# A change to a kernel

A Trainium2 kernel in raw Bass. Each change is traced through the code before it is run; then its result is given, and at the end why.

## The inputs

From the reference program:

~~~python
kernel_name = 'mk_xattn_ffn_d2_seqx_r4_cd0e2e'
~~~

The reference program's inputs, by name, type and shape:

~~~text
x: float32 [16, 256, 256]
itok_S_0_31: int32 [256]
ctx_1024: float32 [16, 256, 256]
mask_1x1xSxS2_fk1: float32 [1, 1, 256, 256]
L0_ffn_w_red: float32 [256, 16]
L0_ffn_wg: float32 [8, 16]
L0_ffn_W1: float32 [8, 256, 512]
L0_ffn_b1: float32 [8, 512]
L0_ffn_W2: float32 [8, 512, 256]
L0_ffn_b2: float32 [8, 256]
L1_xattn_Wq: float32 [256, 256]
L1_xattn_bq: float32 [256]
L1_xattn_Wk: float32 [256, 256]
L1_xattn_bk: float32 [256]
L1_xattn_Wv: float32 [256, 256]
L1_xattn_bv: float32 [256]
L1_xattn_Wo: float32 [256, 256]
L1_xattn_bo: float32 [256]
L1_ffn_gate_w: float32 [1024, 256]
L1_ffn_up_w: float32 [1024, 256]
L1_ffn_down_w: float32 [256, 1024]
L1_ffn_s_in: float32 [1]
L1_ffn_s_in_down: float32 [1]
~~~

## The kernel

This version passes the check below. Parts that the changes do not touch are left out, as marked.

~~~python
from contextlib import ExitStack
import numpy as np
import concourse.bass as bass
from concourse import mybir
ALU = mybir.AluOpType
ACT = mybir.ActivationFunctionType
AX = mybir.AxisListType
F32 = mybir.dt.float32
BF16 = mybir.dt.bfloat16
F16 = mybir.dt.float16
I32 = mybir.dt.int32
I16 = mybir.dt.int16
# ... lines 13 to 24 left out
class Steps:
# ... lines 26 to 29 left out
    def leave(self, times):
        assert self.n - self.start == self.per, (self.n - self.start, self.per)
        self.n = self.start + self.per * times
        self.i = None
# ... lines 34 to 43 left out
def two_layers_kernel(nc, x, itok, ctxT, ctxO, mask, w_redT, wgT, W1, b1, W2, b2,
                      WqT, bq, WkT, bk, WvT, bv, bvc, WoT, bo, gate_w, up_w, down_w, s_in, s_in_down, out):
    NT, D = x.shape
    NB, S = ctxT.shape[1], ctxT.shape[3]
# ... lines 48 to 52 left out
    NTILE = NT // P
# ... lines 54 to 68 left out
    HD = D // NH
# ... lines 70 to 75 left out
    NXT = NTILE + 5
# ... lines 77 to 80 left out
    with es:
# ... lines 82 to 94 left out
        before = sb("before", [P, P])
# ... lines 96 to 103 left out
        epsc = sb("epsc", [P, 1])
        tscr = sb("tscr", [P, 1])
# ... lines 106 to 205 left out
        X2 = sb("X2", [P, NXT, D], F32, ec)
        st2 = sb("st2", [P, NXT, 6], F32, ec)
        mv2 = sb("mv2", [P, NXT, 2], F32, ec)
        sd2 = sb("sd2", [P, NXT], F32, ec)
        rs2 = sb("rs2", [P, NXT], F32, ec)
        nm2 = sb("nm2", [P, NXT], F32, ec)
# ... lines 212 to 274 left out
        s_v, s_p = sem("s_v"), sem("s_p")
# ... lines 276 to 291 left out
        s_cx = [sem(f"s_cx{k}") for k in range(NTILE // 4)]
        s_cst, s_csd = sem("s_cst"), sem("s_csd")
# ... lines 294 to 305 left out
        s_dst, s_dsd, s_xq, s_xqT, s_xqe, s_gm, s_um, s_sil, s_hq, s_hT, s_hTe, s_dn, s_y = [
            sem(n) for n in ("s_dst", "s_dsd", "s_xq", "s_xqT", "s_xqe", "s_gm", "s_um", "s_sil", "s_hq", "s_hT", "s_hTe",
                             "s_dn", "s_y")]
        s_h, s_gs, s_nm2, s_x4 = sem("s_h"), sem("s_gs"), sem("s_nm2"), sem("s_x4")
# ... lines 310 to 316 left out
        def _(sp):
# ... lines 318 to 362 left out
            with sp.Fori(0, NG2 // 2 - 1) as i:
# ... lines 364 to 372 left out
            for t in range(0, NTILE, 4):
# ... lines 374 to 378 left out
            with sp.Fori(0, NTILE // 4) as i:
# ... lines 380 to 383 left out
            for k in range(2):
                sp.wait_ge(s_out[k], 16 * (NTILE // 4) + 16)
        @block.gpsimd
        def _(pool):
# ... lines 388 to 401 left out
            pool.memset(epsc[:], EPS)
            pool.memset(tscr[:], 1.0)
# ... lines 404 to 442 left out
            with pool.Fori(0, NG2 // 2) as i:
# ... lines 444 to 453 left out
            pool.memset(mv2[:], 0.0)
            pool.memset(X2[:, 0:1, :], 0.0)
            pool.memset(X2[:, NTILE + 1:NXT, :], 0.0).then_inc(s_kbz, 1)
            pool.wait_ge(s_flag, 1)
            narrow = pool.value_load(flag[0:1, 0:1], min_val=0, max_val=1)
            with pool.If(narrow == 1):
# ... lines 460 to 466 left out
                def batch(b, p=None):
                    if p is not None:
                        pool.wait_ge(n_kv, p)
                        context(b + 3)
# ... lines 471 to 473 left out
                with pool.Fori(0, NB // 2 - 2) as i:
                    batch(i * 2 + 1, p=i + 2)
            with pool.Else():
                pool.sem_inc(s_cv, 1)
                with pool.Fori(0, NB) as b:
                    pool.wait_ge(s_cv, b + 1)
                    pool.tensor_copy(cb[:], ctxs[:, bass.ds(b, 1), :, 0:S].rearrange("p o c s -> p (o c) s")).then_inc(s_cb, 1)
                pool.wait_ge(s_cv, NB + 1)
            pool.wait_ge(s_wmx, 1)
            pool.partition_all_reduce(gmx[:, 3:6], gmx[:, 0:3], P, bass.bass_isa.ReduceOp.max).then_inc(s_war, 1)
            pool.drain().then_inc(s_cdone, 1)
        @block.scalar
        def _(act):
            act.wait_ge(s_const, N_CONST)
            act.activation(tscr[:], epsc[:], ACT.Sqrt)
            act.wait_ge(s_pe0, 2)
            act.activation(rnorm[:, 0, :], bank[7][:, 0:E2], ACT.Sqrt).then_inc(s_sq0, 1)
            act.wait_ge(s_gw, 1)
            for c in range(DC):
                ins = act.copy(ctxs[:, 0:NB, c, S:S + E2], gwp[:, c, 0:E2].unsqueeze(1).broadcast_to([P, NB, E2]))
            ins.then_inc(s_gwc, 1)
            for b in range(2):
                act.wait_ge(s_ge1, b + 1)
                act.copy(gexT[:, b, :], bank[4 + b]).then_inc(s_get, 1)
            def evacuate(g):
                for p in range(count1(g) // 2):
                    act.wait_ge(s_t, g * 2 + (p + 1))
                    for z in range(2):
                        ins = act.copy(xz[g % 2][:, 2 * p:2 * p + 2, z, :, z * PU:(z + 1) * PU],
                                       bank[p][:].rearrange("p (u c t) -> p u c t", u=2, c=DC)[..., z * PU:(z + 1) * PU])
                    ins.then_inc(s_xt, 1)
            def deviations(g, k):
                act.wait_ge(s_st[k], g + 1)
                var = row[g % 3][:, :, C_MR + 1] if k else mv[:, g % 3, :, 1]
                act.activation(var, var, ACT.Sqrt, bias=epsc[:, 0:1]).then_inc(s_sd[k], 1)
            def normalised(g):
                act.wait_ge(s_nmr, g + 1)
                for u in range(count1(g)):
                    ins = act.activation(xn0[:, u, :], xg[g % NXG][:, u, :], ACT.Identity, bias=nmr[:, g % 2, u:u + 1],
                                         scale=rs[:, g % 2, u:u + 1])
                    if u % 2:
                        ins.then_inc(s_xn, 1)
            deviations(0, 0)
            normalised(0)
            deviations(1, 0)
            evacuate(0)
            normalised(1)
            for g in range(NG):
                if g + 1 < NG:
                    evacuate(g + 1)
                if g + 2 < NG:
                    deviations(g + 2, 0)
                    normalised(g + 2)
                deviations(g, 1)
            act.wait_ge(s_ziv, 1)
            for e in range(1, E2, 2):
                r = act.value_load(zi[0:1, e:e + 1], min_val=0, max_val=E2 * R2)
                act.dma_start(rows_d[bass.ds(r, P), :], zeros[:]).then_inc(s_zd, 16)
            act.activation(tscr[:], tscr[:], ACT.Gelu)
            def scores_rows(g, h):
                act.wait_ge(s_dl, g + 1)
                act.activation(th[:], dl[:], ACT.Tanh, scale=0.5).then_inc(s_th, 1)
                for p in range(2):
                    act.wait_ge(s_tb, g * 2 + (p + 1))
                    act.copy(xt[h][:, 2 * p:2 * p + 2].rearrange("p u c t -> p (u c t)"), bank[p][:]).then_inc(s_xtb, 1)
            scores_rows(0, 0)
            with act.Fori(0, NG2 // 2) as i:
                for h in range(2):
                    g = i * 2 + h
                    def gelu(u):
                        act.wait_ge(s_hb, g * 4 + (u + 1))
                        act.activation(hid[:, u, :], hid[:, u, :], ACT.Gelu).then_inc(s_ge, 1)
                    def hidden_out(u):
                        act.wait_ge(s_ht, g * 4 + (u + 1))
                        act.copy(hidT[:, u % 2].rearrange("p c t -> p (c t)"), bank[4 + u % 2][:]).then_inc(s_hte, 1)
                    gelu(0)
                    gelu(1)
                    hidden_out(0)
                    gelu(2)
                    hidden_out(1)
                    gelu(3)
                    scores_rows(g + 1, 1 - h)
                    hidden_out(2)
                    hidden_out(3)
            act.wait_ge(s_x2, 4 * NG2)
# ... lines 559 to 567 stand in the diff
            act.wait_ge(s_add, 1)
            act.wait_ge(s_flag, 1)
            narrow = act.value_load(flag[0:1, 0:1], min_val=0, max_val=1)
            with act.If(narrow == 1):
                def rows_norm(bt):
                    act.wait_ge(n_ct, bt)
                    for q in range(2):
                        t = bt * 2 + (q + 1)
                        act.activation(xn3[:, q, :], X2[:, bass.ds(t, 1), :].rearrange("p o d -> p (o d)"), ACT.Identity,
                                       bias=nm2[:, bass.ds(t, 1)], scale=rs2[:, bass.ds(t, 1)]).then_inc(n_xn, 1)
                def rows_out(bt):
                    act.wait_ge(n_ct, bt + 1)
                    act.copy(xt3[:].rearrange("p c s -> p (c s)"), bank[6][:]).then_inc(n_xt, 1)
                def queries_out(bt, h):
                    act.wait_ge(n_q, bt + 1)
                    for c in range(DC):
                        ins = act.activation(nQT[h][:, c, :], bank[6][:, c * S:(c + 1) * S], ACT.Identity,
                                             bias=bq4[:, c:c + 1], scale=HD ** -0.5)
                    ins.then_inc(n_qe, 1)
                def values_out(b, q):
                    act.wait_ge(n_cT, b * 2 + (q + 1))
                    act.copy(ctxoT[:].rearrange("p c q -> p (c q)"), bank[0][:, 0:DC * P]).then_inc(n_cTe, 1)
                def exps(b, q):
                    for k in range(2):
                        act.wait_ge(n_sub, b * 4 + (2 * q + k + 1))
                        half = nS[q][:, HG * k:HG * k + HG, :]
                        ins = act.activation(half, half, ACT.Exp)
                    ins.then_inc(n_exp, 1)
                def probs_out(b, q):
                    act.wait_ge(n_pT, b * 2 + (q + 1))
                    act.copy(nPT[q][:], turned).then_inc(n_pTe, 1)
                def keys_out(p):
                    act.wait_ge(n_kv, p + 1)
                    act.wait_ge(n_kb, p * 2)
                    for c in range(DC):
                        ins = act.activation(nK[:, c], bank[1][:, c * 2 * KW:(c + 1) * 2 * KW].rearrange("p (b s) -> p b s", b=2),
                                             ACT.Identity, bias=bkS[:, c:c + 1])
                    ins.then_inc(n_kc, 1)
                def context_out(b, h, first=False):
                    if not first:
                        act.wait_ge(n_pv, b * 2 - 2)
                    V4 = bank[1][KW * h:KW * h + KW, D:2 * D].rearrange("p (n t w) -> p n t w", t=2, w=HD)
                    for t in range(2):
                        ins = act.copy(nVB[h][KW * t:KW * t + KW, :, VW * t:VW * t + HD], V4[:, :, t, :])
                    ins.then_inc(n_va, 1)
                def batch(b, h, first=False, second=False, p=None, last=False, end=False):
                    if not first:
                        probs_out(b - 1, 1)
                        values_out(b - 1, 0)
                    if not last and not end:
                        queries_out(b + 1, 1 - h)
                        if b is not NB - 2:
                            rows_norm(b + 2)
                    if not end:
                        exps(b, 0)
                    if not last and not end:
                        context_out(b + 1, 1 - h, first=first)
                    if not first:
                        values_out(b - 1, 1)
                    if not end:
                        probs_out(b, 0)
                    if not last and not end and b is not NB - 2:
                        rows_out(b + 2)
                    if p is not None:
                        keys_out(p)
                    if not end:
                        exps(b, 1)
                act.wait_ge(s_nm2, 1)
                rows_norm(0)
                act.wait_ge(n_kv, 1)
                for c in range(DC):
                    ins = act.activation(nK[:, c], bank[1][:, c * 2 * KW:(c + 1) * 2 * KW].rearrange("p (b s) -> p b s", b=2),
                                         ACT.Identity, bias=bkS[:, c:c + 1])
                ins.then_inc(n_kc, 1)
                rows_out(0)
                queries_out(0, 0)
                act.wait_ge(s_kbz, 3)
# ... lines 645 to 663 stand in the diff
                    for c in range(DC):
                        act.wait_ge(s_cq, b * DC + (c + 1))
                        act.activation(QT[:, c, :], bank[1 + c % 2][:, 0:S], ACT.Identity, bias=bq4[:, c:c + 1],
                                       scale=HD ** -0.5).then_inc(s_cqe, 1)
                    for j in range(2 * NC4):
                        act.wait_ge(s_sub, b * 8 + (j + 1))
                        act.activation(sm[:, j % 2], sm[:, j % 2], ACT.Exp).then_inc(s_exp, 1)
                        act.wait_ge(s_pT, b * 8 + (j + 1))
                        for k in range(2):
                            ins = act.copy(pt[:, 4 * k:4 * k + 4, :].rearrange("p k q -> p (k q)"), bank[5 + k][:])
                        ins.then_inc(s_pTe, 1)
                        if j % NC4 == NC4 - 1:
                            act.wait_ge(s_cT, b * 2 + (j // NC4 + 1))
                            act.copy(ctxoT[:].rearrange("p c q -> p (c q)"), bank[0][:, 0:DC * P]).then_inc(s_cTe, 1)
                act.wait_ge(s_fin, 2 * NB)
            act.drain().then_inc(s_cdone, 1)
            act.wait_ge(s_dst, 1)
            act.activation(sd2[:], mv2[:, :, 1], ACT.Sqrt, bias=epsc[:, 0:1]).then_inc(s_dsd, 1)
            act.activation(tscr[:], tscr[:], ACT.Silu)
            def rows_norm(g):
                for u in range(4):
                    t = g * 4 + (u + 1)
                    ins = act.activation(x4[:, u, :], X2[:, bass.ds(t, 1), :].rearrange("p o d -> p (o d)"), ACT.Identity,
                                         bias=nm2[:, bass.ds(t, 1)], scale=rs2[:, bass.ds(t, 1)])
                ins.then_inc(s_x4, 1)
                act.wait_ge(s_x4, g + 1)
                act.activation(absx, top(x4[:].rearrange("p u d -> p (u d)")), ACT.Abs).then_inc(s_ax, 1)
            def rows_half(g):
                act.wait_ge(s_vx, g + 1)
                act.mul(xf, top(x4[:].rearrange("p u d -> p (u d)")), ABOVE).then_inc(s_fx, 1)
            act.wait_ge(s_nm2, 3)
            rows_norm(0)
            for n in range(2):
                for k in range(2):
                    act.wait_ge(s_wT, 2 * n + k + 1)
                    ins = act.copy((gT, uT)[n][:, :, k * 512:(k + 1) * 512],
                                   bank[k][:].bitcast(BF16).rearrange("p (c o) -> p c o", c=DC))
                    ins.then_inc(s_wTe, 1)
            def x_out(g):
                act.wait_ge(s_xqT, g + 1)
                act.copy(xqT[:].rearrange("p u c t -> p (u c t)"), bank[0][:].bitcast(BF16)).then_inc(s_xqe, 1)
            def silu(t, u, first=False):
                for k in range(2):
                    act.wait_ge(s_gm, 2 * t + (k + 1))
                    if not first:
                        act.wait_ge(s_h, 2 * t + (k - 3))
                    act.activation(sil[:, u % 2, k * 512:(k + 1) * 512], bank[2 + k][:], ACT.Silu,
                                   scale=gmx[:, 8:9]).then_inc(s_sil, 1)
            def hidden_size(t, u):
                act.wait_ge(s_h, 2 * t + 2)
                act.activation(absh[:, u * FF:(u + 1) * FF], top(hh[u // 2][:, (u % 2) * FF:(u % 2 + 1) * FF]),
                               ACT.Abs).then_inc(s_ah, 1)
            def hidden_half(g, p):
                act.wait_ge(s_vh, g * 2 + (p + 1))
                act.mul(hf[p][:], top(wraw[:, p, :]), ABOVE).then_inc(s_fh, 1)
            act.wait_ge(s_gs, 1)
            rows_half(0)
            x_out(0)
            rows_norm(1)
            for u in range(4):
                silu(u, u, first=u < 2)
                if u:
                    hidden_size(u - 1, u - 1)
            hidden_size(3, 3)
            for t in range(DC):
                act.wait_ge(s_wT, 4 + t + 1)
                act.copy(dT[:, :, t * P:(t + 1) * P], bank[t][:].bitcast(BF16)
                         .rearrange("p (c o) -> p c o", c=FT)).then_inc(s_wTe, 1)
            def hidden_out(g, u):
                act.wait_ge(s_hT, g * 4 + (u + 1))
                act.copy(hqT[:, u % 2].rearrange("p c t -> p (c t)"), bank[(6, 0, 6, 6)[u]][:].bitcast(BF16)).then_inc(s_hTe, 1)
            def group(i, first=False, last=False):
                t = i * 4 + 4
                rows_half(i + 1)
                if not first:
                    hidden_out(i - 1, 2)
                hidden_half(i, 0)
                if not first:
                    hidden_out(i - 1, 3)
                x_out(i + 1)
                hidden_half(i, 1)
                silu(t, 0)
                silu(t + 1, 1)
                hidden_size(t, 0)
                silu(t + 2, 2)
                hidden_size(t + 1, 1)
                silu(t + 3, 3)
                hidden_size(t + 2, 2)
                hidden_size(t + 3, 3)
                if not last:
                    rows_norm(i + 2)
                hidden_out(i, 0)
                hidden_out(i, 1)
            NGR = NTILE // 4
            group(0, first=True)
            with act.Fori(0, NGR - 3) as i:
                group(i + 1)
            group(NGR - 2, last=True)
            for p in range(2):
                hidden_out(NGR - 2, 2 + p)
                hidden_half(NGR - 1, p)
            for u in range(4):
                hidden_out(NGR - 1, u)
        @block.tensor
        def _(pe):
            pe.wait_ge(s_const, 2)
            pe.wait_ge(s_dv0, 1)
            pe.matmul(bank[0][:, 0:E1], before[:], ohs[:, 0, :], start=True, stop=True)
            pe.matmul(bank[0][:, E1:2 * E1], before[:], ohs[:, 1, :], start=True, stop=False)
            pe.matmul(bank[0][:, E1:2 * E1], ones[:], ohs[:, 0, :], start=False, stop=True)
            for c in range(2):
                ins = pe.matmul(bank[1][0:E1, 0:1], ohs[:, c, :], ones[:, 0:1], start=c == 0, stop=c == 1)
            ins.then_inc(s_pe0, 1)
            pe.wait_ge(s_cen, 1)
# ... lines 778 to 858 left out
            with pe.Fori(0, NG2 // 2) as i:
# ... lines 860 to 909 left out
            with pe.If(narrow == 1):
# ... lines 911 to 937 left out
                def score(b, h, q, first=False):
# ... lines 939 to 946 left out
                    for c in range(DC):
                        for k in range(4):
                            w = slice(32 * k, 32 * k + 32)
# ... lines 950 to 985 left out
                def batch(b, h, first=False, p=None, last=False, end=False):
                    if not first:
                        probs_in(b - 1, 1, last=end)
                        project_turn(b - 1, 0)
                    if not last and not end:
                        queries(b + 1)
                    if not first:
                        project(b - 1, 0)
                    if not end:
                        score(b, h, 1, first=first)
                    if not first:
                        weigh(b - 1, 1 - h, 1)
                    if not end:
                        probs_in(b, 0)
                    if not first:
                        project_turn(b - 1, 1)
                    if not last and not end and b is not NB - 2:
                        rows_in(b + 2)
                    if p is not None:
                        keys_values(p)
                    if not first:
                        project(b - 1, 1)
                    if not last and not end:
                        score(b + 1, 1 - h, 0)
                    if not end:
                        weigh(b, h, 0, first=first)
# ... lines 1012 to 1019 left out
                batch(0, 0, first=True, p=1)
                with pe.Fori(0, NB // 2 - 2) as i:
                    batch(i * 2 + 1, 1)
                    batch(i * 2 + 2, 0, p=i + 2)
                batch(NB - 3, 1)
                batch(NB - 2, 0)
                batch(NB - 1, 1, last=True)
                batch(NB, 0, end=True)
                pe.wait_ge(n_fin, 2 * NB + 1)
            with pe.Else():
                with pe.Fori(0, NB) as b:
# ... lines 1031 to 1170 left out
            NGR = NTILE // 4
# ... lines 1172 to 1174 left out
            with pe.Fori(0, NGR - 2) as k:
# ... lines 1176 to 1186 left out
        def _(v):
# ... lines 1188 to 1380 left out
                st.link(v.scalar_tensor_tensor(niF[:, 1, :], R[:, :, C_ID], -1.0, niF[:, 1, :], ALU.add, ALU.add))
                v.tensor_copy(niU[:, h, :], niF[:, 1, :])
                v.wait_ge(s_th, g + 1)
                ts(num[:], th[:], 1.0, None, ALU.add)
                st.link(ts(den[:], th[:], -1.0, 1.0, ALU.mult, ALU.add))
                st.link(v.reciprocal(den[:], den[:]))
                st.link(tt(num[:], num[:], den[:], ALU.mult))
                st.link(red(sco[:, 0, :], num[:], AX.X, ALU.add))
                st.link(v.reciprocal(sco[:, 1 + h, :], sco[:, 0, :]))
                v.sem_inc(s_idle, 1)
            next_rows(0, 0, 0)
            next_scores(0, 0)
            with v.Fori(0, NG2 // 2) as i:
                st.enter(i, 2 * 8)
                for h in range(2):
                    g = i * 2 + h
                    def context_size():
                        red(boundc[:, bass.ds(g, 1)], ctxs[:, bass.ds(i * 3 + 2 * h, 2), :, 0:S].rearrange("p b c s -> p (b c) s"),
                            AX.XY, ALU.max, apply_absolute_value=True)
                    def expert(u):
                        return v.value_load(b_exp[0:1, bass.ds(g * 4 + u, 1)], min_val=0, max_val=E2 - 1)
                    def hidden(u):
                        ex = expert(u)
                        v.wait_ge(s_h1, g * 4 + (u + 1))
                        tt(hid[:, u, :], bank[2 + u % 2][:], b1s[:, bass.ds(ex, 1), :].rearrange("p o s -> p (o s)"),
                           ALU.add).then_inc(s_hb, 1)
                    def outs(u):
                        ex = expert(u)
                        v.wait_ge(s_o, g * 4 + (u + 1))
                        tt(oT[:, u % 2, :], bank[6 + u % 2][:, 0:D], b2s[:, bass.ds(ex, 1), :].rearrange("p o s -> p (o s)"),
                           ALU.add).then_inc(s_ot, 1)
                        v.wait_ge(s_ot, g * 4 + (u + 1))
                        v.scalar_tensor_tensor(row[h][:, u, 0:D], oT[:, u % 2, :], sco[:, 1 + h, u:u + 1], row[h][:, u, 0:D],
                                               ALU.mult, ALU.add).then_inc(s_x2, 1)
                    hidden(0)
                    hidden(1)
                    hidden(2)
                    context_size()
                    outs(0)
                    next_rows(g + 1, 1 - h, i + h)
                    hidden(3)
                    next_scores(g + 1, 1 - h)
                    outs(1)
                    outs(2)
                    outs(3)
                st.leave(NG2 // 2)
            v.wait_ge(s_x2, 4 * NG2)
            red(bound[:, 2:3], boundc[:], AX.X, ALU.max).then_inc(s_bnd, 1)
            v.drain().then_inc(s_bdone, 1)
            v.wait_ge(s_bndT, 1)
            red(boundm[:], bank[6][0:8, 0:P], AX.X, ALU.max).then_inc(s_bnd, 1)
            v.wait_ge(s_bndT, 2)
            st.link(v.tensor_copy(boundA[:], bank[6][0:1, P:P + 8]))
            q1, k1, c1, bq1, bk1, m1, g1 = (boundA[0:1, n:n + 1] for n in range(7))
            st.link(v.scalar_tensor_tensor(mrow[0:1, 0, 0:1], q1, 512.0, bq1, ALU.mult, ALU.add))
            st.link(tt(mrow[0:1, 1, 0:1], c1, k1, ALU.mult))
            st.link(v.scalar_tensor_tensor(mrow[0:1, 1, 0:1], mrow[0:1, 1, 0:1], 256.0, bk1, ALU.mult, ALU.add))
            st.link(tt(mrow[0:1, 2, 0:1], mrow[0:1, 0, 0:1], mrow[0:1, 1, 0:1], ALU.mult))
            st.link(ts(mrow[0:1, 2, 0:1], mrow[0:1, 2, 0:1], float(HD) / 2, 400.0, ALU.mult, ALU.add))
            st.link(v.scalar_tensor_tensor(mrow[0:1, 0, 0:1], m1, 1.0e-6, g1, ALU.mult, ALU.add))
            st.link(tt(mrow[0:1, 2, 0:1], mrow[0:1, 2, 0:1], mrow[0:1, 0, 0:1], ALU.add))
            ts(flag[:], mrow[0:1, 2, 0:1], 0.0, None, ALU.is_lt).then_inc(s_flag, 1)
            v.wait_ge(s_flag, 1)
            narrow = v.value_load(flag[0:1, 0:1], min_val=0, max_val=1)
            def all_rows(done):
                v.sem_inc(s_idle, 1)
                for t in range(1, NTILE + 1):
                    ins = v.bn_aggr(mv2[:, t, :], st2[:, t, :])
                ins.then_inc(done, 1)
            v.wait_ge(s_bdone, 3)
            v.wait_ge(s_kbz, 1)
            def some_stats(k, steps):
                v.wait_ge(s_cx[k], 16)
                v.sem_inc(s_idle, 1)
                for t in range(1 + 4 * k, 5 + 4 * k):
                    ins = v.bn_stats(st2[:, t, :], X2[:, t, :])
                steps.link(ins)
                v.sem_inc(s_idle, 1)
                for t in range(1 + 4 * k, 5 + 4 * k):
                    ins = v.bn_aggr(mv2[:, t, :], st2[:, t, :])
# ... lines 1461 to 1467 stand in the diff
            def normed(out_, t):
                src = X2[:, bass.ds(t + 1, 1), :].rearrange("p o d -> p (o d)")
                if len(out_.shape) == 3:
                    src = src.rearrange("p (b k) -> p b k", k=BLOCK)
                return ts(out_, src,
                          mv2[:, bass.ds(t + 1, 1), 0:1].rearrange("p o d -> p (o d)"), rs2[:, bass.ds(t + 1, 1)],
                          ALU.subtract, ALU.mult)
            def weight_sizes():
                v.wait_ge(s_wl, 16 * 5)
                for n in range(3):
                    ins = red(gmx[:, n:n + 1], wraw[:, n, :], AX.X, ALU.max, apply_absolute_value=True)
                ins.then_inc(s_wmx, 1)
            with v.If(narrow == 1):
                stn = Steps(v, s_vn)
                v.wait_ge(s_kbz, 3)
                def keys_in(p, b, h):
                    v.wait_ge(n_kc, p + 1)
                    tt(nKB[h][:].rearrange("p c (t s) -> p c t s", t=2), nK[:, :, h, :].unsqueeze(2).broadcast_to([P, DC, 2, KW]),
                       own2[:].unsqueeze(1).unsqueeze(3).broadcast_to([P, DC, 2, KW]), ALU.mult).then_inc(n_kb, 1)
                def masked(b, q):
                    v.wait_ge(n_S, b * 2 + (q + 1))
                    tt(nS[q][:].rearrange("p (k m) s -> p k m s", k=4), scored.rearrange("p k (m s) -> p k m s", m=4),
                       maskS[:, q, S - KW:S].unsqueeze(1).unsqueeze(1).broadcast_to([P, 4, 4, KW]), ALU.add).then_inc(n_add, 1)
                def shift(b, q):
                    v.wait_ge(n_add, b * 2 + (q + 1))
                    red(nM[q][:], nS[q][:], AX.X, ALU.max).then_inc(n_max, 1)
                    v.wait_ge(n_max, b * 2 + (q + 1))
                    for k in range(2):
                        half = nS[q][:, HG * k:HG * k + HG, :]
                        tt(half, half, bc(nM[q][:, HG * k:HG * k + HG], KW), ALU.subtract).then_inc(n_sub, 1)
                def divide(b, q):
                    v.wait_ge(n_pv, b * 2 + (q + 1))
                    O3 = bank[7][:, 0:NH * VW].rearrange("p (h w) -> p h w", w=VW)
                    stn.link(v.reciprocal(rsum[:], O3[:, :, HD]))
                    tt(nC[q][:].rearrange("p (h w) -> p h w", w=HD), O3[:, :, 0:HD], bc(rsum[:], HD),
                       ALU.mult).then_inc(n_cn, 1)
                def add_rows(b, q):
                    v.wait_ge(n_wo, b * 2 + (q + 1))
                    stn.link(tt(fo[:], bank[0][:, D:2 * D], boS[:], ALU.add))
                    xr = X2[:, bass.ds(b * 2 + (q + 1), 1), :].rearrange("p o d -> p (o d)")
                    tt(xr, fo[:], xr, ALU.add).then_inc(n_fin, 1)
                def new_stats(b, q):
                    v.wait_ge(n_fin, b * 2 + (q + 2))
                    return v.bn_stats(st2[:, bass.ds(b * 2 + (q + 1), 1), :].rearrange("p o w -> p (o w)"),
                                      X2[:, bass.ds(b * 2 + (q + 1), 1), :].rearrange("p o d -> p (o d)"))
                stn.link(red(own2[:], ownh[:].rearrange("p (r t) -> p t r", t=2), AX.X, ALU.add))
                inverse_rows(0, stn)
                keys_in(0, 0, 0)
                some_stats(1, stn)
                v.wait_ge(n_bo, 1)
                tt(boS[:], boS[:], bank[7][:, 0:D], ALU.add).then_inc(n_fin, 1)
# ... lines 1519 to 1549 stand in the diff
                add_rows(b - 1, 0)
                new_stats(b - 1, 0)
                masked(b, 1)
                divide(b - 1, 1)
                shift(b, 1)
                weight_sizes()
                add_rows(b - 1, 1)
                new_stats(b - 1, 1)
                for q in range(2):
                    divide(b, q)
                    add_rows(b, q)
                    ins = new_stats(b, q)
                stn.link(ins)
                all_rows(s_dst)
            with v.Else():
# ... lines 1565 to 1572 stand in the diff
                        normed(xn3[:, q, :], b * 2 + q).then_inc(s_cxn, 1)
                    for n in range(DC):
                        v.wait_ge(s_ck, b * DC + (n + 1))
                        v.scalar_tensor_tensor(KB[:, n, :].rearrange("p (h s) -> p h s", h=HG), bm(bank[1 + n][:, 0:S], HG),
                                               bkS[:, n:n + 1], bc(ownh[:], S), ALU.add, ALU.mult).then_inc(s_cke, 1)
                    v.wait_ge(s_cv, b + 2)
                    for k in range(2):
                        ins = tt(V[:, k, :], bank[3 + k][:, 0:NH * VW], bvS[:], ALU.add)
                    ins.then_inc(s_cve, 1)
                    for j in range(2 * NC4):
                        q, c = j // NC4, j % NC4
                        v.wait_ge(s_S, b * 8 + (j + 1))
                        if j >= 2:
                            v.wait_ge(s_pT, b * 8 + (j - 1))
                        for k in range(2):
                            ins = tt(sm[:, j % 2, 2 * k:2 * k + 2, :], bank[3 + k][:].rearrange("p (m s) -> p m s", m=2),
                                     bm(maskS[:, q, :], 2), ALU.add)
                        ins.then_inc(s_add, 1)
                        v.wait_ge(s_add, b * 8 + (j + 2))
                        stg.link(red(nm[:, j % 2, :], sm[:, j % 2], AX.X, ALU.max))
                        tt(sm[:, j % 2], sm[:, j % 2], bc(nm[:, j % 2, :], S), ALU.subtract).then_inc(s_sub, 1)
                        if c == NC4 - 1:
                            v.wait_ge(s_pv, b * 8 + (j + 1))
                            O3 = bank[7][:, 0:NH * VW].rearrange("p (h w) -> p h w", w=VW)
                            stg.link(v.reciprocal(rsum[:], O3[:, :, HD]))
                            tt(ctxo[:].rearrange("p (h w) -> p h w", w=HD), O3[:, :, 0:HD], bc(rsum[:], HD), ALU.mult).then_inc(s_cn, 1)
                            v.wait_ge(s_wo, b * 2 + (q + 1))
                            stg.link(tt(fo[:], bank[1][:, 0:D], boS[:], ALU.add))
                            xr = X2[:, bass.ds(b * 2 + (q + 1), 1), :].rearrange("p o d -> p (o d)")
                            tt(xr, fo[:], xr, ALU.add).then_inc(s_fin, 1)
                    stg.leave(NB)
                weight_sizes()
                v.wait_ge(s_fin, 2 * NB)
                for t in range(1, NTILE + 1):
                    ins = v.bn_stats(st2[:, t, :], X2[:, t, :])
                stg.link(ins)
                all_rows(s_dst)
            v.drain().then_inc(s_cdone, 1)
            v.wait_ge(s_cdone, 4)
            v.wait_ge(s_dsd, 1)
            st.link(v.reciprocal(rs2[:], sd2[:]))
            st.link(ts(rs2[:], rs2[:], gmx[:, 6:7], 1.0 / FP4_MAX, ALU.mult, ALU.mult))
            v.scalar_tensor_tensor(nm2[:], mv2[:, :, 0], -1.0, rs2[:], ALU.mult, ALU.mult).then_inc(s_nm2, 1)
            def scales(parts):
                n, spans = 0, []
                for src, nt, nb, gs in parts:
                    spans.append(slice(n, n + nt * nb))
                    n += nt * nb
                amax, e8, m8_, sc8, inv8, tmp = (blk[:, r, 0:n] for r in range(6))
                for (src, nt, nb, gs), o in zip(parts, spans):
                    ins = red(amax[:, o].rearrange("p (t b) -> p t b", t=nt), src.rearrange("p t k b -> p t b k"),
                              AX.X, ALU.max, apply_absolute_value=True)
                st.link(ins)
                for (src, nt, nb, gs), o in zip(parts, spans):
                    ins = ts(tmp[:, o], amax[:, o], 1.0 / FP4_MAX, gs, ALU.mult, ALU.mult)
                st.link(ins)
                st.link(ts(amax, tmp, FP8_MAX, None, ALU.min))
                st.link(ts(e8.bitcast(I32), amax.bitcast(I32), 0x7F800000, None, ALU.bitwise_and))
                st.link(ts(m8_, e8, FP8_NORM, 1.5 * 2.0 ** 20, ALU.max, ALU.mult))
                st.link(tt(tmp, amax, m8_, ALU.add))
                st.link(tt(sc8, tmp, m8_, ALU.subtract))
                st.link(ts(tmp, sc8, FP8_TINY, None, ALU.max))
                st.link(v.reciprocal(inv8, tmp))
                ts(blkb[:, 0:n], sc8, 1.0 / FINE, None, ALU.mult)
                for (src, nt, nb, gs), o in zip(parts, spans):
                    ins = ts(inv8[:, o], inv8[:, o], gs, FINE, ALU.mult, ALU.mult)
                st.link(ins)
            def values(*parts, fill=None):
                room = ((qb1[:], qb2[:]), (wraw[:, 2, 0:NQ // 2].bitcast(F16), wraw[:, 2, NQ // 2:NQ].bitcast(F16)))
                last = [None, None]
                def each(op):
                    for k, (dst, src, a, nt, nb, o, read, done) in enumerate(parts):
                        if last[k]:
                            st.need(last[k])
                        n = nt * nb * BLOCK
                        last[k] = st.put(op(parts[k], room[k][0][:, 0:n], room[k][1][:, 0:n]))
                def v4(ap, part):
                    return ap.rearrange("p (t k b) -> p t k b", t=part[3], k=BLOCK)
                def spread(ap, part):
                    nt, nb, o = part[3:6]
# ... lines 1653 to 1703 left out
            rows_c, hid_c = slice(0, NBX), slice(NBX, NBX + NBH)
            pair_c = [slice(NBX + p * NBH // 2, NBX + (p + 1) * NBH // 2) for p in range(2)]
# ... lines 1706 to 1746 left out
            def group(g, later):
# ... lines 1748 to 1750 left out
                block_scales(slice(0, NBX + NBH))
# ... lines 1752 to 1782 left out
            with v.Fori(0, NTILE // 4 - 2) as i:
                st.enter(i, 19)
                group(i + 1, True)
                st.leave(NTILE // 4 - 2)
            g = NTILE // 4 - 1
# ... lines 1788 to 1798 left out
def kernel(x, itok_S_0_31, ctx_1024, mask_1x1xSxS2_fk1, L0_ffn_w_red, L0_ffn_wg, L0_ffn_W1, L0_ffn_b1, L0_ffn_W2,
# ... lines 1800 to 1805 left out
    B, S, D = x.shape
    NH, HD = 16, D // 16
# ... lines 1808 to 1817 left out
    def part(a, axis):
# ... lines 1819 to 1825 left out
    arrays = {
# ... lines 1827 to 1837 left out
        "WqT": c(part(L1_xattn_Wq, 1)),
        "bq": c(A(L1_xattn_bq).reshape(D // P, P).T),
        "WkT": c(part(L1_xattn_Wk, 1)),
# ... lines 1841 to 1861 left out
~~~

## The check

Each version is built for the chip and then run in the instruction-level simulator with its race detector on. The run must end, and the outputs must be finite and agree with the reference within bounds. A version can fail by a data race, a semaphore race, a deadlock, NaN or inf, wrong values, a read of memory that it has not written, or a refusal by the build. The simulator fills memory that was never written with NaN and refuses most reads of bytes that still belong to an earlier tile.

## Change 1, to the kernel above

~~~diff
--- before.py
+++ after.py
@@ -559,9 +559,10 @@
             act.drain().then_inc(s_bdone, 1)
             act.wait_ge(s_cst, 1)
             act.activation(sd2[:, 0:5], mv2[:, 0:5, 1], ACT.Sqrt, bias=epsc[:, 0:1]).then_inc(s_csd, 1)
-            def other_rows():
-                act.wait_ge(s_cst, NTILE // 4)
-                act.activation(sd2[:, 5:NXT], mv2[:, 5:NXT, 1], ACT.Sqrt, bias=epsc[:, 0:1]).then_inc(s_csd, 1)
+            def other_rows(part):
+                act.wait_ge(s_cst, (3, NTILE // 4)[part - 1])
+                r = slice(5, 13) if part == 1 else slice(13, NXT)
+                act.activation(sd2[:, r], mv2[:, r, 1], ACT.Sqrt, bias=epsc[:, 0:1]).then_inc(s_csd, 1)
                 act.activation(tscr[:], tscr[:], ACT.Exp)
             act.wait_ge(s_cw, 16 * 10)
             act.mul(bq4[:], bqS[:], 0.25).then_inc(s_add, 1)
@@ -645,19 +646,26 @@
                 context_out(0, 0, first=True)
                 rows_norm(1)
                 rows_out(1)
-                other_rows()
+                other_rows(1)
                 act.wait_ge(s_nm2, 2)
                 batch(0, 0, first=True, p=1)
-                with act.Fori(0, NB // 2 - 2) as i:
-                    batch(i * 2 + 1, 1)
-                    batch(i * 2 + 2, 0, p=i + 2)
+                batch(1, 1)
+                batch(2, 0, p=2)
+                batch(3, 1)
+                other_rows(2)
+                act.wait_ge(s_nm2, 3)
+                batch(4, 0, p=3)
+                with act.Fori(0, NB // 2 - 4) as i:
+                    batch(i * 2 + 5, 1)
+                    batch(i * 2 + 6, 0, p=i + 4)
                 batch(NB - 3, 1)
                 batch(NB - 2, 0)
                 batch(NB - 1, 1, last=True)
                 batch(NB, 0, end=True)
                 act.wait_ge(n_fin, 2 * NB + 1)
             with act.Else():
-                other_rows()
+                other_rows(1)
+                other_rows(2)
                 with act.Fori(0, NB) as b:
                     act.wait_ge(s_ct, b + 1)
                     act.copy(xt3[:].rearrange("p c s -> p (c s)"), bank[0][:]).then_inc(s_cxt, 1)
@@ -1461,7 +1469,7 @@
                 ins.then_inc(s_cst, 1)
             def inverse_rows(part, steps):
                 v.wait_ge(s_csd, part + 1)
-                r = (slice(0, 5), slice(5, NXT))[part]
+                r = (slice(0, 5), slice(5, 13), slice(13, NXT))[part]
                 steps.link(v.reciprocal(rs2[:, r], sd2[:, r]))
                 v.scalar_tensor_tensor(nm2[:, r], mv2[:, r, 0], -1.0, rs2[:, r], ALU.mult, ALU.mult).then_inc(s_nm2, 1)
             some_stats(0, st)
@@ -1519,31 +1527,39 @@
                 some_stats(2, stn)
                 masked(0, 0)
                 shift(0, 0)
-                for k in range(3, 6):
-                    some_stats(k, stn)
+                inverse_rows(1, stn)
                 keys_in(0, 1, 1)
                 masked(0, 1)
                 shift(0, 1)
-                for k in range(6, NTILE // 4):
-                    some_stats(k, stn)
-                inverse_rows(1, stn)
+                some_stats(3, stn)
                 masked(1, 0)
                 v.wait_ge(n_fin, 1)
-                with v.Fori(0, NB // 2 - 1) as i:
+                def batch(b, h, p, between=None, behind=None):
+                    divide(b - 1, 0)
+                    shift(b, 0)
+                    keys_in(p, b + 1, 1 - h)
+                    if between:
+                        between()
+                    add_rows(b - 1, 0)
+                    masked(b, 1)
+                    new_stats(b - 1, 0)
+                    divide(b - 1, 1)
+                    shift(b, 1)
+                    if behind:
+                        behind()
+                    add_rows(b - 1, 1)
+                    masked(b + 1, 0)
+                    new_stats(b - 1, 1)
+                batch(1, 1, 1, between=lambda: some_stats(4, stn), behind=lambda: some_stats(5, stn))
+                batch(2, 0, 1, between=lambda: some_stats(6, stn), behind=lambda: some_stats(7, stn))
+                batch(3, 1, 2)
+                inverse_rows(2, stn)
+                batch(4, 0, 2)
+                with v.Fori(0, NB // 2 - 3) as i:
                     stn.enter(i, 8)
-                    for b, h, p in ((i * 2 + 1, 1, i + 1), (i * 2 + 2, 0, i + 1)):
-                        divide(b - 1, 0)
-                        shift(b, 0)
-                        keys_in(p, b + 1, 1 - h)
-                        add_rows(b - 1, 0)
-                        masked(b, 1)
-                        new_stats(b - 1, 0)
-                        divide(b - 1, 1)
-                        shift(b, 1)
-                        add_rows(b - 1, 1)
-                        masked(b + 1, 0)
-                        new_stats(b - 1, 1)
-                    stn.leave(NB // 2 - 1)
+                    batch(i * 2 + 5, 1, i + 3)
+                    batch(i * 2 + 6, 0, i + 3)
+                    stn.leave(NB // 2 - 3)
                 b = NB - 1
                 divide(b - 1, 0)
                 shift(b, 0)
@@ -1565,8 +1581,8 @@
                 stg = Steps(v, s_vg)
                 for k in range(1, NTILE // 4):
                     some_stats(k, stg)
-                inverse_rows(0, stg)
-                inverse_rows(1, stg)
+                for k in range(3):
+                    inverse_rows(k, stg)
                 with v.Fori(0, NB) as b:
                     stg.enter(b, 8 + 2 * 2)
                     for q in range(2):
~~~

### Trace

**Step 1. Hunks in order.**
- Scalar `other_rows` takes a part. Part 1 waits `s_cst` 3 and takes the square root of `mv2` rows 5–12 into `sd2`. Part 2 waits `NTILE // 4` and does rows 13 to NXT-1. Each part increments `s_csd`.
- Scalar narrow branch: `other_rows(1)` precedes batch 0. Batches 1 to 4 are unrolled. `other_rows(2)` and `wait_ge(s_nm2, 3)` sit before batch 4, and the loop becomes `NB // 2 - 4` trips from batch 5.
- Scalar Else: both parts are called in order.
- Vector `inverse_rows`: three slices of `rs2`/`nm2`, each call incrementing `s_nm2`.
- Vector narrow branch: `inverse_rows(1)` moves up, `some_stats(3..7)` are spread out, and batches 1 to 4 are unrolled around `inverse_rows(2)`. The loop becomes `NB // 2 - 3` trips.
- Vector Else: `inverse_rows` is called for 0, 1 and 2.

**Step 2. Sizes.** The line defining NB is only `NB, S = ctxT.shape[1], ctxT.shape[3]`. The old vector code ran `some_stats` up to `NTILE // 4`, and the new code ends at k = 7, which suggests NTILE = 32. Rows used are two per batch, so NB = 16 and NXT = 37. Statistics k cover rows 1+4k to 4+4k, so k = 0 is rows 1–4, k = 1, 2 are rows 5–12, and k = 3..7 are rows 13–32. The three slices match these groups. Rows 33–36 of `mv2` come from `pool.memset(mv2[:], 0.0)`, and Vector passes `v.wait_ge(s_kbz, 1)` before any `s_cst` increment.

**Step 3. Does Scalar see the right row statistics?** `rows_norm(bt)` reads rows 2bt+1 and 2bt+2.
- Batch 0 asks for `rows_norm(2)`, rows 5 and 6, after `wait_ge(s_nm2, 2)`.
- Batches 1, 2 and 3 ask for rows 7–8, 9–10 and 11–12, all in part 1.
- Batch 4 asks for rows 13–14, after `act.wait_ge(s_nm2, 3)`.

The part 2 write covers columns from 13, so it is disjoint from rows 11–12. Inside this branch the split is covered.

**Step 4. Loop indices.** Scalar's loop has 16//2-4 = 4 trips. Trip 0 is batches 5 and 6 with p = 4, and trip 3 is batches 11 and 12 with p = 7. Batches 13, 14 and 15 follow statically. Vector's loop has 5 trips: trip 0 is b = 5, 6 with p = 3, trip 2 is 9, 10 with p = 5, and trip 4 is 13, 14 with p = 7. The old p was i+1 with b = 2i+1; for b = 5 that gives 3, so it agrees. `stn.enter(i, 8)` expects eight links. Each batch has two divides and two `add_rows`, four links, so two batches give eight. The assertion in `leave` holds.

**Step 5. Does the earlier `inverse_rows(1)` deadlock?** Vector stops at `v.wait_ge(s_csd, 2)` after `shift(0, 0)`. Scalar increments it in `other_rows(1)`, which needs `s_cst` 3, supplied by `some_stats(2)` before `masked(0, 0)`. Scalar must first pass `rows_out(1)`, which waits `n_ct` 2 from TensorE. TensorE's lines before `batch(0, 0, first=True, p=1)` are left out, so whether that count needs `keys_in(0, 1, 1)` cannot be read. The printed order puts score 1 only inside batch 0, so the second key block is not visibly needed earlier.

**Step 6. Does the pair `other_rows(2)` / `inverse_rows(2)` deadlock?** Scalar waits for `s_cst` 8 after its batch 3. Vector gives the eighth in `some_stats(7)` inside batch 2. That batch needs `divide(1, 1)`, fed by Scalar's `probs_out(1, 1)` in batch 2, already passed. Vector reaches `inverse_rows(2)` after batch 3, which ends with `masked(4, 0)`. TensorE's batch 3 scores batch 4, and the queries come from Scalar's `queries_out(4, ...)` in batch 3. `keys_in(2, 4, 0)` waits `n_kc` 3: one from the prologue, one from p = 1, one from p = 2 in Scalar's batch 2. That `keys_out(2)` waits `n_kb` 4, met by Vector's keys for batches 0 to 3. No cycle appears.

**Step 7. Are raw rows read before they are changed?** `some_stats(4)` in batch 1 reads X2 rows 17–20, while `add_rows(0, ...)` touches rows 1–2. `some_stats(7)` reads rows 29–32 in batch 2. `new_stats` writes `st2` rows 1 and up, away from these. Each load is awaited by `v.wait_ge(s_cx[k], 16)`. This is clean.

**Step 8. Totals of the changed semaphores past the branch.** `s_csd` ends at 3; its printed waiters are `inverse_rows` alone, at 1, 2, 3.

For `s_nm2`, the old passes were two `inverse_rows` increments, then a third from the end of the attention part:
`v.scalar_tensor_tensor(nm2[:], mv2[:, :, 0], -1.0, rs2[:], ...).then_inc(s_nm2, 1)`.
Scalar's consumer in the last part was, and still is:
`act.wait_ge(s_nm2, 3)` followed by `rows_norm(0)`.
Now both branches call `inverse_rows` three times, so `s_nm2` is 3 before that final write, which brings it to 4. No hunk touches this wait. In the narrow branch Scalar itself already passed the value 3 before batch 4, so the later wait holds nothing back.

**Step 9. Does something else order that access?** Scalar issues `act.activation(sd2[:], ...).then_inc(s_dsd, 1)`, then the Silu warm-up on `tscr`, then the satisfied wait, then `rows_norm(0)`, which reads `nm2` and `rs2` columns 1–4 as bias and scale. Vector, after `v.wait_ge(s_dsd, 1)`, writes `rs2[:]` by reciprocal, rewrites it with the `gmx` factor, then writes `nm2[:]`. Those writes follow Scalar's `s_dsd` increment, and nothing Scalar waits on afterwards follows them before `rows_norm(0)`. `s_gs` is waited only later. The Trainium skill's overview states that engines run in parallel and synchronize only through semaphores, so a slow table load for Silu is no ordering. The reads and writes share the bytes of `rs2` and `nm2` unordered.

**Step 10. Is it a semaphore race instead?** All `s_nm2` increments are Vector's, in one chain, and a wait for 3 is met by the third one definitely. The fault is the data access behind it. Wrong scale values would be its consequence.

**Step 11. Weighing.** The loop split, the statistics parts and the handshakes hold on the printed lines. The stale threshold in the final wait exists in either branch and on every schedule. The forecast is a data race on `rs2`/`nm2` between Vector's final rewrite and Scalar's `rows_norm(0)`. Wrong values rank behind it, and a deadlock in the unseen TensorE prologue is a small remainder.

Verdict before the run: it fails with a data race (chance of passing: 4 in 100).

### Result

The version failed with a data race.

~~~text
RaceCondition: Single-core race (core 0)
WRITE(rs2) without proper synchronization with prior op READ(rs2) which is Activation instruction #485, but this WRITE is only synchronized with Activation instructions through #483.
Prior Instruction I-1862 : ACT Activation wait:S[s_nm2]>=3 out=[dt.float32@x4_set:[[1024, 128], [1, 256]]] in=[dt.float32@X2_set+256:[[9472, 128], [1, 256]], dt.float32@nm2_set+1:[[37, 128], [1, 1]], dt.float32@rs2_set+1:[[37, 128], [1, 1]], 0] func=ActivationFunctionType.Identity 
Current Instruction I-8587 : DVE Reciprocal wait:S[s_dsd]>=1 out=[dt.float32@rs2_set:[[37, 128], [1, 37]]] in=[dt.float32@sd2_set:[[37, 128], [1, 37]]]  update:S[s_v]++1
~~~

## Trying a fix

Steps 8 and 9 found this: Activation #485, the Identity reading `nm2` and `rs2` from column 1, is `rows_norm(0)` behind `s_nm2>=3`, already met by `inverse_rows(2)`. Vector's Reciprocal, behind `s_dsd>=1`, overwrites `rs2`. The final `s_nm2` increment is now the fourth, so that wait must ask for 4.

~~~diff
--- before.py
+++ after.py
@@ -700,5 +700,5 @@
                 act.wait_ge(s_vx, g + 1)
                 act.mul(xf, top(x4[:].rearrange("p u d -> p (u d)")), ABOVE).then_inc(s_fx, 1)
-            act.wait_ge(s_nm2, 3)
+            act.wait_ge(s_nm2, 4)
             rows_norm(0)
             for n in range(2):
~~~

Both branches give three increments of `s_nm2` and the closing write of `nm2` gives the fourth, so a wait for 4 puts `rows_norm(0)` behind both rewrites of `rs2` and that of `nm2`. Vector needs only `s_dsd` and `s_cdone`, which Scalar signals earlier, so no cycle arises. The wait for 3 before batch 4 stays right. What remains is a fault in the unrolled narrow branch or in left-out waits that the first message hid. Chance of passing: 88 in 100.

The patched version passed the check.

The run confirms the changed wait in the simulator, but the patched version was not run on a chip. It cures the fault by restoring the order held before, and keeps the split and its overlap. One run takes one side of `narrow == 1`, so the other rests on counting. The forecast's "which Scalar signals earlier" is too wide: Scalar gives one part of `v.wait_ge(s_cdone, 4)`; Pool and Vector also increment it, and the fourth increment stands in left-out lines.

## Why change 1 failed

The deciding rule is the Trainium skill's overview page: engines run in parallel and synchronize only through semaphores. Before the change, two `inverse_rows` calls plus the final `nm2` write made 3, so the same wait protected the read. The last increment follows both `rs2` writes through `st.link`. With the changed producers and the wait still at 3, a chip could normalise with scales lacking the `gmx` factor, or half-written ones; not run.

The trace in hindsight. The forecast was right. Steps 8 and 9 decided it, and both hold.

One detail of step 6 is false: Vector's batch 3 ends with `new_stats(2, 1)`, which comes after `masked(4, 0)`. Its wait for `n_fin` 7 is fed by Vector's own writes, so the argument stands. The sizes of step 2 hold: the message's `nm2` stride of 37 confirms NXT = 37, so NTILE = 32.

Step 5 rested on left-out TensorE lines, and step 6 on partly printed ones. The patched version keeps the same order of batches and ends, so no deadlock showed on the branch that the run took. Step 10's choice of a data race over a semaphore race is borne out; wrong values as a consequence were not shown.

To carry over. When a change alters how many increments of a counting semaphore come before a wait, as by splitting a producer into more parts, recount every absolute threshold on that semaphore, including waits far outside the hunks.
